# A change to a kernel

A Trainium2 kernel in raw Bass. Each change is traced through the code before it is run; then its result is given, and at the end why.

## The inputs

From the reference program:

~~~python
kernel_name = 'mk_gnn_ffn_d1_gnn_r8_32d505'
~~~

The reference program's inputs, by name, type and shape:

~~~text
x: float32 [6250, 256]
src: int32 [200000]
dst: int32 [200000]
edge_type_16: int32 [200000]
edge_weight1: float32 [200000, 1]
L0_gnn_weight: float32 [8, 256, 256]
L0_gnn_w_comp: float32 [16, 8]
L0_gnn_h_bias: float32 [256]
L0_gnn_loop_weight: float32 [256, 256]
L0_ffn_gate_w: float32 [256, 16]
L0_ffn_gate_b: float32 [16]
L0_ffn_w1: float32 [16, 256, 512]
L0_ffn_b1: float32 [16, 512]
L0_ffn_w2: float32 [16, 512, 256]
L0_ffn_b2: float32 [16, 256]
L0_ffn_gamma: float32 [256]
L0_ffn_beta: float32 [256]
~~~

## The kernel

This version passes the check below. Parts that the changes do not touch are left out, as marked.

~~~python
import numpy as np
import concourse.bass as bass
from concourse import mybir
from concourse.alu_op_type import AluOpType as ALU
F32 = mybir.dt.float32
BF16 = mybir.dt.bfloat16
I32 = mybir.dt.int32
ACT = mybir.ActivationFunctionType
AX = mybir.AxisListType
P = 128
N, H = 6250, 256
E = 200000
R, B = 16, 8
X, F, K = 16, 512, 2
EPS = 1e-5
HC, FC = H // P, F // P
WIN = 16
# ... lines 18 to 23 left out
NT2 = -(-NW // TW)
# ... lines 25 to 29 left out
NT = 2 * NT2
LANES = P // R
NBLK = 1568
# ... lines 33 to 45 left out
SC = -(-STEPS // CS) * CS
# ... lines 47 to 50 left out
assert sum(n for _, n, _ in CHUNK) == TURNS - FIRST and all(n % NS == 0 for _, n, _ in CHUNK) and FIRST % NS == 0
# ... lines 52 to 65 left out
CTL = 20
assert U <= 2 * NB - 1 and NWP % 2 == 0 and TW % 4 == 0 and WL % 4 == 0
RB = 56
GB = 14
ROWS = 8
AHEAD = 4
IB = 2 * (RB // GB)
EG = 2
CTL_PART = (84, 72, 64, 60)
assert NBLK % RB == 0 and RB % GB == 0 and RB % ROWS == 0 and AHEAD < ROWS and sum(CTL_PART) == TURNS and all(n % NS == 0 for n in CTL_PART)
assert all(t + n <= 8 * i <= TURNS for t, n, i in CHUNK)
# ... lines 77 to 83 stand in the diff
assert SLOTS % SB == 0 and SB % XS == 0 and SB % 2 == 0
def at_least_one(e, loaded, held):
    for to, of in zip(held, loaded):
        e.reg_alu(to, of, 1, ALU.max)
    return held
def clear_semaphores(nc):
# ... lines 90 to 110 left out
        self.eng, self.sem, self.base, self.n = eng, sem, 0, 0
    def add(self, ins):
        self.n += 1
        return ins.then_inc(self.sem, 1)
# ... lines 115 to 121 left out
def turns(e, n, body, ch=None):
# ... lines 123 to 131 left out
        ch.base, ch.n = base + n0 + i * per, 0
        body(i)
        assert ch.n == per
    ch.base, ch.n = base, n0 + n * per
def later(i):
    return not isinstance(i, int) or i > 0
# ... lines 138 to 149 left out
        self.ctl = dram("ctl_rows", (TURNS * CTL,), I32)
        self.pairs = dram("pair_rows", (TURNS,), I32)
# ... lines 152 to 156 left out
class EdgeBlocks:
    TYP, DST, WGT = range(3)
# ... lines 159 to 175 left out
XQ = [(q * 5, min(q * 5 + 5, NT2 - 1)) for q in range(5)]
def row_stats(e, xt, st, s_st, t0, t1):
    for t in range(t0, t1):
        for m in range(2):
            e.bn_stats(st[:, 2 * t + m, :], xt[:, t, m * H:(m + 1) * H]).then_inc(s_st, 1)
def edges_in(nc, d, x, src, dst, typ, wgt, unsorted, xt, s_x):
    from contextlib import ExitStack
    ctx = ExitStack()
    with ctx:
        def sb(name, shape, dt=F32):
            return ctx.enter_context(nc.sbuf_tensor(name, shape, dt))
        def sem(name):
            return ctx.enter_context(nc.semaphore(name))
# ... lines 189 to 191 left out
        st, mv = sb("st", [P, NT, 6]), sb("mv", [P, NT, 2])
        var, rstd, half, nmr = (sb(n, [P, NT]) for n in ("var", "rstd", "half", "nmr_x"))
        half_i = sb("half_i", [P, NT], I32)
        psF = ctx.enter_context(nc.psum_tensor("psF", [P, BANK], F32))
        s_pad, s_cp, s_in, s_d, s_rose, s_sum, s_xz = (sem(n) for n in ("pads", "copied", "dst_in", "dve", "rose", "summed", "x_zero"))
        s_st, s_nm = sem("x_stats"), sem("nmr")
# ... lines 198 to 201 left out
        def _(e):
# ... lines 203 to 215 left out
            e.wait_ge(s_st, NT)
# ... lines 217 to 226 left out
            e.tensor_scalar(nmr[:, :], nmr[:, :], -1.0, None, ALU.mult).then_inc(s_nm, 1)
# ... lines 228 to 235 left out
            e.wait_ge(s_sum, 1)
# ... lines 237 to 241 left out
        def _(e):
            e.wait_ge(s_rose, 1)
            e.matmul(psF[0:1, 0:1], rose[:, :], ones[:, :], start=True, stop=True).then_inc(s_sum, 1)
# ... lines 245 to 273 left out
def sort_edges(nc, d, src, dst, typ, wgt, unsorted, s_sent):
    from contextlib import ExitStack
    ctx = ExitStack()
    with ctx:
        def sb(name, shape, dt=F32):
            return ctx.enter_context(nc.sbuf_tensor(name, shape, dt))
        def sem(name):
            return ctx.enter_context(nc.semaphore(name))
        D = len(s_sent)
# ... lines 283 to 301 left out
        s_in, s_c, s_d, s_cnt, s_sum = sem("in"), sem("const"), sem("dve"), sem("counted"), sem("summed")
# ... lines 303 to 309 left out
        def _(e):
            with if_unsorted(e):
                for c, a in enumerate((src, dst, typ)):
                    e.dma_start(ids[:, c, :], a.rearrange("(p n) -> p n", p=EC)).then_inc(s_in, 16)
                e.dma_start(wf[:, :], wgt.rearrange("(p n) -> p n", p=EC)).then_inc(s_in, 16)
# ... lines 315 to 328 left out
        def _(e):
            with if_unsorted(e):
                e.iota(win_no[:, :], [[1, NW]], base=0, channel_multiplier=0, allow_small_or_imprecise_dtypes=True).then_inc(s_c, 1)
                e.iota(tri_i[:, :], [[1, EC]], base=0, channel_multiplier=-1, allow_small_or_imprecise_dtypes=True).then_inc(s_c, 1)
                with e.Fori(0, EL // D) as i:
                    for k in range(D):
                        e.wait_ge(s_rd, D * i + k + 1)
                        e.sem_inc(s_p, 1)
                        e.indirect_dma_start(d.rec, bass.IndirectOffsetOnAxis(ap=to[k][:, 0:1], axis=0), row[k][:, :], None).then_inc(s_sent[k], 16)
        @blk.tensor
        def _(e):
            with if_unsorted(e):
                e.wait_ge(s_cnt, 1)
                e.matmul(psC[0:EC, 0:NW], ones[:, :], place[:, :], start=True, stop=True)
                e.matmul(psB[0:EC, 0:NW], tri[:, :], place[:, :], start=True, stop=True).then_inc(s_sum, 1)
        @blk.vector
        def _(e):
            with if_unsorted(e):
# ... lines 347 to 363 left out
                e.wait_ge(s_sum, 1)
# ... lines 365 to 381 left out
                def columns(i):
                    for k in range(D):
# ... lines 384 to 386 left out
                        e.tensor_copy(row[k][:, :], rec[:, bass.ds(D * i + k, 1), :].rearrange("p i c -> p (i c)")).then_inc(s_rd, 1)
# ... lines 388 to 392 left out
def steps(nc, d, ident, tables, room, pairs, jcol, wcol, spread, srcT, xt, s_feat, w_comp, wcd, halfs, win_n):
    from contextlib import ExitStack
    ctx = ExitStack()
    with ctx:
        def sb(name, shape, dt=F32):
            return ctx.enter_context(nc.sbuf_tensor(name, shape, dt))
        def sem(name):
            return ctx.enter_context(nc.semaphore(name))
# ... lines 401 to 422 left out
        ps = [pb(f"psS{i}") for i in range(4)]
        psJ = pb("psJ")
        psR = [pb(f"psR{i}") for i in range(2)]
        s_sti, s_room, s_first = sem("start_i"), sem("room"), sem("first")
        s_c, s_d, s_st, s_sg, s_cnt, s_j, s_jc = (sem(n) for n in ("const", "dve", "started", "signed", "counted", "jrow", "jcol"))
# ... lines 428 to 432 left out
        def _(e):
# ... lines 434 to 445 left out
            with nc.allow_non_contiguous_dma("a word of every GB-th block"):
                e.dma_start(room[0:1, RB // GB - 1:RB // GB - 1 + NBLK // GB].unsqueeze(2), d.starts.rearrange("(o m g) -> o m g", o=1, g=GB)[:, :, 0:1]).then_inc(s_room, 16)
# ... lines 448 to 460 left out
        def _(e):
            def signs(k):
# ... lines 463 to 465 left out
                e.activation(signed[k % 2][:, :], step_no[0:EP, :], ACT.Sign, bias=start_n[:, i:i + 1]).then_inc(s_sg, 1)
# ... lines 467 to 471 left out
            e.activation(src_f[:, :], src[:, :], ACT.Copy, bias=float(N - 1), scale=-1.0).then_inc(s_srcf, 1)
            for k in range(2, len(SIGNED)):
                signs(k)
            for q in range(4):
                n = min(4, EB - 4 * q)
                e.wait_ge(s_col, q + 1)
                e.copy(srcT[:, :].rearrange("n (p i) -> n i p", i=EB)[:, 4 * q:4 * q + n, :], psR[q % 2][:, 0:n * EP].rearrange("n (i p) -> n i p", i=n)).then_inc(s_colr, 1)
        @blk.vector
        def _(e):
# ... lines 481 to 485 left out
            e.memset(room[:, :], 1).then_inc(s_sti, 1)
# ... lines 487 to 494 left out
            for k, i in enumerate(plain):
                if k >= 2:
                    e.wait_ge(s_cnt, plain[k - 2] + 1)
                e.tensor_scalar(started[k % 2][:, :], step_no[0:EP, :], start[:, i:i + 1], None, ALU.is_ge).then_inc(s_st, 1)
# ... lines 499 to 511 left out
        def _(e):
            e.wait_ge(s_d, 3)
            def started_sum(i):
# ... lines 515 to 518 left out
                else:
                    k = plain.index(i)
                    e.wait_ge(s_st, k + 1)
# ... lines 522 to 543 left out
def expand(nc, d, wcd, halfs, win_n, ident, tables, wend, pairs, jcol, wcol, spread, dstS, wgtS, coefS, s_got, s_feat, srcT, rows, s_row):
    from contextlib import ExitStack
    ctx = ExitStack()
    with ctx:
        def sb(name, shape, dt=F32):
            return ctx.enter_context(nc.sbuf_tensor(name, shape, dt))
        def sem(name):
            return ctx.enter_context(nc.semaphore(name))
        def pb(name):
            return [ctx.enter_context(nc.psum_tensor(f"{name}{i}", [P, BANK], F32)) for i in range(2)]
        GR = 8
        edge = [sb(f"edge{g}", [P, 3, P], I32) for g in range(GR)]
        typ, dst = ([edge[g][:, k, :] for g in range(GR)] for k in (EdgeBlocks.TYP, EdgeBlocks.DST))
        wgt = [edge[g][:, EdgeBlocks.WGT, :].bitcast(F32) for g in range(GR)]
# ... lines 558 to 583 left out
        s_js, s_cz, s_ctl = sem("js"), sem("ctl_ready"), sem("ctl")
# ... lines 585 to 595 left out
        def _(e):
# ... lines 597 to 599 left out
            def ahead(j):
                if j >= AHEAD:
                    e.wait_ge(s_row[(j - AHEAD) % ROWS], 16 * ((j - AHEAD) // ROWS + 1))
                e.indirect_dma_start(rows[:, j * H:(j + 1) * H], None, d.feat, bass.IndirectOffsetOnAxis(ap=srcT[:, j:j + 1], axis=0)).then_inc(s_row[j % ROWS], 16)
            for g in range(SG):
# ... lines 605 to 610 left out
                e.indirect_dma_start(edge[g % GR][:, :, :].rearrange("p k n -> p (k n)"), None, d.edges.rearrange("j k n -> j (k n)"),
                                     bass.IndirectOffsetOnAxis(ap=jcol[:, g:g + 1], axis=0)).then_inc(s_got[g % GR], 16)
# ... lines 613 to 620 left out
        def _(e):
# ... lines 622 to 625 left out
            e.dma_start(d.ctl.rearrange("(p n) -> p n", p=CP), rows_c[:, :, :].rearrange("p t c -> p (t c)")).then_inc(s_ctl, 16)
            e.dma_start(d.pairs.rearrange("(p n) -> p n", p=CP), rows_p[:, :, :].rearrange("p t c -> p (t c)")).then_inc(s_ctl, 16)
            e.wait_ge(s_ctl, 32)
            for q, n in enumerate(CTL_PART):
                t0 = sum(CTL_PART[0:q])
                e.dma_start(tables[32 * q:32 * q + 1, 0:n * CTL], d.ctl[t0 * CTL:(t0 + n) * CTL].rearrange("(o n) -> o n", o=1)).then_inc(s_ctl, 16)
            e.dma_start(pairs[:, 2:TURNS // 2 + 2, :].rearrange("o t c -> o (t c)"), d.pairs.rearrange("(o n) -> o n", o=1)).then_inc(s_ctl, 16)
            def coefs_out(n):
                e.wait_ge(s_co, n + 1)
                if n < NEAR:
                    e.dma_start(d.coef[:, 0:(NEAR * CS - LATE) * B], coefS[:, LATE * B:NEAR * CS * B]).then_inc(s_near, 16)
# ... lines 637 to 648 left out
        def _(e):
# ... lines 650 to 654 left out
            def group(g):
# ... lines 656 to 658 left out
                e.copy(wgtS[:, g * P:g * P + n], psT[g % 2][:, P:P + n]).then_inc(s_tc, 1)
# ... lines 660 to 665 left out
            for n in range(total):
# ... lines 667 to 672 left out
                if OP0 <= n < OP0 + EB:
# ... lines 674 to 678 left out
                    e.activation(opened[i % 2][:, :], win_no[0:EP, :], ACT.Sign, bias=win_n[:, i:i + 1]).then_inc(s_op, 1)
        @blk.tensor
        def _(e):
            def group(g):
# ... lines 683 to 687 left out
                e.transpose(psT[g % 2][:, P:2 * P], wgt[g % GR][:, :], ident[:, :]).then_inc(s_tp, 1)
# ... lines 689 to 718 left out
        def _(e):
# ... lines 720 to 795 left out
            ch(e.scalar_tensor_tensor(wend[:, 0:NWP // 2 - 1], second(win_no), float(EP * EB // 2), second(psN), ALU.add, ALU.add))
            ends = wend[:, 0:NWP // 2 - 1]
            ch(whole_turns(e, ch, ends, ends, ends))
            ch(e.memset(wend[:, NWP // 2 - 1:WPAD // 2], TURNS))
def moments(e, ch, st, mv, n):
    ch(e.tensor_tensor(mv[:, :, 0], st[:, :, 1], st[:, :, 4], ALU.add))
    ch(e.tensor_scalar(mv[:, :, 0], mv[:, :, 0], 0.5, None, ALU.mult))
    ch(e.tensor_tensor(mv[:, :, 1], st[:, :, 1], st[:, :, 4], ALU.subtract))
    ch(e.tensor_tensor(mv[:, :, 1], mv[:, :, 1], mv[:, :, 1], ALU.mult))
    ch(e.tensor_scalar(mv[:, :, 1], mv[:, :, 1], 0.25, None, ALU.mult))
    ch(e.tensor_tensor(st[:, :, 2], st[:, :, 2], st[:, :, 5], ALU.add))
    ch(e.scalar_tensor_tensor(mv[:, :, 1], st[:, :, 2], 1.0 / n, mv[:, :, 1], ALU.mult, ALU.add))
def identity(nc, ident, ident_i):
    with nc.semaphore("id_i") as s_i, nc.Block() as blk:
        @blk.gpsimd
        def _(e):
            e.iota(ident_i[:, :], [[1, P]], base=0, channel_multiplier=-1, allow_small_or_imprecise_dtypes=True).then_inc(s_i, 1)
        @blk.vector
# ... lines 814 to 820 stand in the diff
        def sb(name, shape, dt=F32):
            return ctx.enter_context(nc.sbuf_tensor(name, shape, dt))
        def sem(name):
            return ctx.enter_context(nc.semaphore(name))
        zero = sb("zero", [P, H])
        S = [sb(f"S{h}", [P, U * ZC]) for h in range(NS)]
# ... lines 827 to 835 left out
        mv = small[:, 12:16].rearrange("p (m k) -> p m k", m=2)
# ... lines 837 to 849 left out
        s_ft, s_xr, s_tile, s_gr, s_y, s_st = sem("ft_in"), sem("xr_in"), sem("tile_done"), sem("tile_read"), sem("y_done"), sem("rows_st")
# ... lines 851 to 855 left out
        def _(e):
            for c in range(HC):
                e.dma_start(wb[:, c, :, :], a["L0_gnn_weight"].rearrange("b (c p) o -> c p b o", p=P)[c, :, :, :]).then_inc(s_w, 16)
            e.dma_start(lw[:, :, :], a["L0_gnn_loop_weight"].rearrange("(c p) o -> p c o", p=P)).then_inc(s_w, 16)
            e.dma_start(hb[:, :], a["L0_gnn_h_bias"].partition_broadcast(P)).then_inc(s_w, 16)
            e.dma_start(choice[0][:, :], a["L0_ffn_gate_b"].partition_broadcast(P)).then_inc(s_gb, 16)
            e.dma_start(gw[:, :, :], a["L0_ffn_gate_w"].rearrange("(c p) e -> p c e", p=P)).then_inc(s_w, 16)
            def rows_in(i):
                for j in range(RB):
                    e.wait_ge(s_row[j % ROWS], i * (RB // ROWS * 16) + (j // ROWS + 1) * 16)
                    e.sem_inc(s_in, 1)
            i0 = 0
            for k, (t, n, i1) in enumerate(CHUNK):
# ... lines 869 to 872 left out
                e.dma_start(coefS[:, c], d.coef[:, c]).then_inc(s_late[k], 16)
# ... lines 874 to 877 left out
        def _(e):
            regs, room_held = ([e.alloc_register(f"{n}{q}") for q in range(IB)] for n in ("room", "room_held"))
            e.iota(choice[1][:, :], [[1, X]], base=-X, channel_multiplier=0, allow_small_or_imprecise_dtypes=True).then_inc(s_xno, 1)
            e.iota(node.rearrange("p (m n) -> p m n", m=2), [[1, 2], [2, WIN // 2]], base=0, channel_multiplier=0, allow_small_or_imprecise_dtypes=True).then_inc(s_node, 1)
            def blocks(group):
                if group % IB == 0 or group == EG:
                    i = group // IB
                    e.load(regs, room[0:1, i * IB:(i + 1) * IB])
# ... lines 886 to 889 left out
                for j in range(group * GB, (group + 1) * GB):
                    e.wait_ge(s_in, j - AHEAD + 1)
                    e.indirect_dma_start(rows[:, j % RB * H:(j % RB + 1) * H], None, d.feat, bass.IndirectOffsetOnAxis(ap=srcT[:, j:j + 1], axis=0)).then_inc(s_row[j % ROWS], 16)
            for group in range(EG, NBLK // GB):
                blocks(group)
        @blk.vector
# ... lines 896 to 914 stand in the diff
                e.wait_ge(s_st, 32 * tile1)
                ch(e.tensor_tensor(y[0:Q, :, :], psG[0:Q, :].rearrange("p (m f) -> p m f", m=2), hb[0:Q, :].unsqueeze(1).to_broadcast([Q, 2, H]), ALU.add))
                e.sem_inc(s_gr, 1)
                e.wait_ge(s_xr, 16 * tile1)
                ch(e.scalar_tensor_tensor(h[0:Q, :, :].rearrange(flat), y[0:Q, :, :].rearrange(flat), 0.0, h[0:Q, :, :].rearrange(flat), ALU.max, ALU.add))
                for m in range(2):
                    ch.add(e.bn_stats(st[0:Q, m, :], h[0:Q, m, :]))
                ch.wait()
                e.sem_inc(s_wt, 1)
# ... lines 924 to 930 stand in the diff
                ch(e.tensor_scalar(r.bitcast(I32), ri[0:Q, :], -1.0, float(0x5f3759df), ALU.mult, ALU.add))
                for _ in range(3):
                    ch(e.tensor_tensor(t, v, r, ALU.mult))
                    ch(e.tensor_tensor(t, t, r, ALU.mult))
# ... lines 935 to 941 stand in the diff
            regs, look_held = [e.alloc_register(f"look{k}") for k in range(2)], [e.alloc_register("look_held")]
            def look(i):
                e.load(regs, pairs[0:1, bass.ds(i, 1), :])
                with e.If(e.snap(regs[0], min_val=0, max_val=1)):
                    nodes(e.snap(at_least_one(e, regs[1:2], look_held)[0], min_val=1, max_val=NT2), P)
            def pair(i, t0, c0, h0):
# ... lines 948 to 950 left out
                e.tensor_tensor(both, dstS[:, bass.ds(turn * U, 2 * U)].unsqueeze(2).to_broadcast([P, 2 * U, WIN]),
                                node_h.unsqueeze(1).to_broadcast([P, 2 * U, WIN]), ALU.is_equal).then_inc(s_hot, 1)
                e.wait_ge(s_hot, turn + 1)
                e.tensor_tensor(both, both, wgtS[:, bass.ds(turn * U, 2 * U)].unsqueeze(2).to_broadcast([P, 2 * U, WIN]), ALU.mult).then_inc(s_hot, 1)
                for h in range(2):
# ... lines 956 to 959 left out
                    e.tensor_tensor(S[h0 + h][:, :].rearrange("p (s b n) -> p s b n", s=U, b=B), both[:, h * U:(h + 1) * U, :].unsqueeze(2).to_broadcast([P, U, B, WIN]),
                                    coefS[:, bass.ds((i * NS + (c0 + h0 + h)) * U * B, U * B)].rearrange("p (s b) -> p s b", b=B).unsqueeze(3).to_broadcast([P, U, B, WIN]),
# ... lines 962 to 986 left out
        def _(e):
# ... lines 988 to 995 left out
            def y_columns(base, n, turn, Q):
                e.wait_ge(s_y, turn)
# ... lines 998 to 1010 left out
            def f_columns(tile1, Q):
                e.wait_ge(s_ft, tile1 * 16)
                e.wait_ge(s_gr, tile1)
# ... lines 1014 to 1018 left out
            def tile_product(tile1, nw):
                e.wait_ge(s_w, 16 * (HC + 3))
                e.wait_ge(s_z, tile1 * (TW // 2) if nw == TW else (tile1 - 1) * (TW // 2) + nw // 2)
# ... lines 1022 to 1029 left out
                Q = nw * WIN // 2
# ... lines 1031 to 1045 left out
                e.wait_ge(s_fev, tile1)
# ... lines 1047 to 1079 left out
        def _(e):
            e.wait_ge(s_zr, 1)
            def features_in(t, Q):
                e.dma_start(fts[0:Q, :], d.feat[bass.ds(t * GN2, 2 * Q), :].rearrange("(p m) f -> p (m f)", m=2)).then_inc(s_ft, 16)
            def rows_in(t, nw):
                if nw == TW:
                    e.dma_start(h[:, :, :], a["x"][bass.ds(t * GN2, GN2), :].rearrange("(p m) f -> p m f", m=2)).then_inc(s_xr, 16)
                else:
                    e.dma_start(h[0:TAIL, :, :], a["x"][t * GN2:N, :].rearrange("(p m) f -> p m f", m=2)).then_inc(s_xr, 16)
            def rows_out(t, Q):
                for to, of in ((d.y[1:NPAD + 1, :], y), (d.h, h)):
                    e.dma_start(to[bass.ds(t * GN2, 2 * Q), :].rearrange("(p m) f -> p m f", m=2), of[0:Q, :, :]).then_inc(s_st, 16)
# ... lines 1092 to 1094 left out
            def columns_out(to, of, Q, done):
                if Q == P:
                    e.copy(to[:, :], of[:, :]).then_inc(done, 1)
                else:
                    e.copy(to[:, :].rearrange("p (c q) -> p c q", q=P)[:, :, 0:Q], of[:, :].rearrange("p (c q) -> p c q", q=P)[:, :, 0:Q]).then_inc(done, 1)
            def logits_out(base, n, t, Q):
                of = filled(base, n)
                e.copy(logit[0:Q, bass.ds(2 * t, 2), :].rearrange("p m e -> p (m e)"), of[0:Q, 0:2 * X]).then_inc(s_ev, 1)
            features_in(0, P)
            rows_in(0, TW)
            for to in (d.y, d.two):
                e.dma_start(to[0:1, :], zero[0:1, :]).then_inc(s_st, 16)
            regs, ends = ([e.alloc_register(f"{n}{k}") for k in range(TW // 2)] for n in ("end", "end_held"))
            def tiles(t, nw):
# ... lines 1109 to 1122 left out
                if later(t):
                    e.wait_ge(s_y, t + 1)
# ... lines 1125 to 1135 left out
                if later(t):
                    e.wait_ge(s_st, 32 * (t + 1))
# ... lines 1138 to 1143 left out
            e.wait_ge(s_y, NT2 + 1)
# ... lines 1145 to 1148 left out
            e.wait_ge(s_st, 32 * (NT2 + 1))
EARLY = NT - 6
def chosen(e, ch, logits, choice, work, t0, t1):
    gb, xno, best, hot, both = choice
    logit, tmp, pick = work
# ... lines 1154 to 1173 left out
def route(nc, choice, ident, w1, w2, logits, w1s, w2s, s_win, wgt, slot_x, at_rows):
    from contextlib import ExitStack
    ctx = ExitStack()
    with ctx:
        def sb(name, shape, dt=F32):
            return ctx.enter_context(nc.sbuf_tensor(name, shape, dt))
        def sem(name):
            return ctx.enter_context(nc.semaphore(name))
        gb, xno, best, hot, both = choice
        logit = sb("logit_b", [P, NT - EARLY, X])
        few = sb("few", [P, NT - EARLY, X])
        diff = sb("diff", [P, NT])
        sd = sb("sd2", [P, NT])
# ... lines 1187 to 1190 left out
        part = sb("part", [P, 1])
# ... lines 1192 to 1207 left out
        lo, hi, row = (sb(n, [P, NT, K]) for n in ("pos_lo", "pos_hi", "row_no"))
        GT = 5
        in_lane = [sb(f"in_lane{k}", [P, GT * K, P]) for k in range(2)]
        D = 4
# ... lines 1212 to 1224 left out
        Q = [(0, X // 2), (X // 2, X)]
# ... lines 1226 to 1244 left out
        def _(e):
            e.iota(lane[:, :], [[1, P]], base=0, channel_multiplier=0, allow_small_or_imprecise_dtypes=True).then_inc(s_c, 1)
            e.iota(part[:, :], [[0, 1]], base=0, channel_multiplier=1, allow_small_or_imprecise_dtypes=True).then_inc(s_c, 1)
# ... lines 1248 to 1251 left out
        def _(e):
# ... lines 1253 to 1260 left out
            e.matmul(psX[0:1, 0:P], sx[:, 0:1], ident[:, :], start=True, stop=True).then_inc(s_sxt, 1)
# ... lines 1262 to 1270 left out
        def _(e):
            e.wait_ge(s_df, 1)
            e.activation(sd[:, :], diff[:, :], ACT.Exp).then_inc(s_e, 1)
            e.wait_ge(s_hi, 1)
            for j in range(NT * K):
# ... lines 1276 to 1281 left out
                e.activation(off[n % 2][:, :], tile_no[:, :], ACT.Abs, bias=hi_n[:, t, k:k + 1]).then_inc(s_off, 1)
# ... lines 1283 to 1285 left out
                e.activation(tile_of(j), off[n % 2][:, :], ACT.Relu, bias=row[:, t, k:k + 1], scale=-32768.0).then_inc(s_tileA, 1)
        @blk.vector
        def _(e):
# ... lines 1289 to 1345 left out
            for j in range(NT * K):
# ... lines 1347 to 1357 left out
                e.tensor_scalar(tile_of(j), tile_no[:, :], hi[:, t, k:k + 1], row[:, t, k:k + 1], ALU.is_equal, ALU.mult).then_inc(s_tile, 1)
# ... lines 1359 to 1368 left out
def experts(nc, d, b1, b2, w1s, w2s, s_win, ident, slot_x, at_rows, s_in, s_out, kept):
    from contextlib import ExitStack
    ctx = ExitStack()
    with ctx:
        def sb(name, shape, dt=F32):
            return ctx.enter_context(nc.sbuf_tensor(name, shape, dt))
        def sem(name):
            return ctx.enter_context(nc.semaphore(name))
        def pb(name):
            return ctx.enter_context(nc.psum_tensor(name, [P, BANK], F32))
        b1r = sb("b1_rows", [X * FC, P])
        b1T = sb("b1T", [P, X * FC])
        b2b = sb("b2_b", [P, X * H])
        xs = [sb(f"xs{k}", [P, H]) for k in range(XS)]
        xT = [sb(f"xT{k}", [P, H]) for k in range(2)]
# ... lines 1384 to 1394 stand in the diff
        def _(e):
            e.dma_start(b1r[:, :], b1.rearrange("e (c p) -> (e c) p", p=P)).then_inc(s_b, 16)
            e.dma_start(b2b[:, :], b2.rearrange("e f -> (e f)").partition_broadcast(P)).then_inc(s_b2, 16)
            for s in s_win:
                e.wait_ge(s, 16 * (HC + FC))
                e.sem_inc(s_wx, 1)
            for t in range(HK):
                e.dma_start(kept[:, t, :], d.h[t * GN2:(t + 1) * GN2, :].rearrange("(p m) f -> p (m f)", m=2)).then_inc(s_kept, 16)
            e.wait_ge(s_kept, 16 * HK)
        def load_experts(e, at, n):
            e.load(n, slot_x[0:1, bass.ds(at, len(n))])
            return [e.snap(r, min_val=0, max_val=X - 1) for r in n]
        @blk.gpsimd
# ... lines 1408 to 1414 stand in the diff
                e.indirect_dma_start(d.two, bass.IndirectOffsetOnAxis(ap=at_rows[:, n + 4, 1:2], axis=0), os_[n % 2][:, :], None).then_inc(s_out[n % 2], 16)
            for n in range(XS + 2):
                fetch(n)
            for n in range(SLOTS):
                if n + XS + 2 < SLOTS + 2:
                    fetch(n + XS + 2)
# ... lines 1421 to 1423 left out
            for k in range(XS):
                e.wait_ge(s_in[k], 16 * len(range(k, SLOTS + 2, XS)))
        @blk.scalar
        def _(e):
            regs = [e.alloc_register(f"ax{k}") for k in range(SB)]
            e.wait_ge(s_b1, 1)
            def relu(n, k, wait, ex):
                e.wait_ge(s_h, n + 1)
                if wait:
                    e.wait_ge(s_o, n - 1)
                for c in range(FC):
                    last = e.activation(hT[k][:, c * P:(c + 1) * P], psH[k][:, c * P:(c + 1) * P], ACT.Relu, bias=b1T[:, bass.ds(ex * FC + c, 1)])
                last.then_inc(s_hc, 1)
            relu(0, 0, False, load_experts(e, 0, regs[0:1])[0])
            def slots(i):
                ex = load_experts(e, SB * i + 1, regs)
                for k in range(SB):
                    relu(SB * i + k + 1, (k + 1) % 2, later(i) or k >= 1, ex[k])
            turns(e, SLOTS // SB, slots)
        @blk.tensor
        def _(e):
            def x_tp(n, k, q, turn, wait):
                e.wait_ge(s_in[q], 16 * (turn + 1))
                if wait:
                    e.wait_ge(s_xc, n - 1)
                for c in range(HC):
                    last = e.transpose(psX[k][:, c * P:(c + 1) * P], xs[q][:, c * P:(c + 1) * P], ident[:, :])
                last.then_inc(s_xt, 1)
            def h_mm(n, k, wait):
                e.wait_ge(s_xc, n + 1)
                e.wait_ge(s_w1, n + 1)
                if wait:
                    e.wait_ge(s_hc, n - 1)
# ... lines 1457 to 1460 left out
                last.then_inc(s_h, 1)
            def o_mm(n, k, wait, ex):
                e.wait_ge(s_hc, n + 1)
                if wait:
                    e.wait_ge(s_oc, n - 1)
                for c in range(FC):
                    last = e.matmul(psO[k][:, 0:H], hT[k][:, c * P:(c + 1) * P], w2s[:, bass.ds(ex, 1), c, :].rearrange("p e f -> p (e f)"), start=(c == 0), stop=(c == FC - 1))
                last.then_inc(s_o, 1)
            regs = [e.alloc_register(f"ex{k}") for k in range(SB)]
            e.wait_ge(s_b, 16)
            e.transpose(psB[:, 0:X * FC], b1r[:, :], ident[0:X * FC, 0:X * FC]).then_inc(s_bt, 1)
            x_tp(0, 0, 0, 0, False)
            x_tp(1, 1, 1, 0, False)
            h_mm(0, 0, False)
            def slots(i):
                ex = load_experts(e, SB * i, regs)
                for k in range(SB):
                    n = SB * i + k
                    x_tp(n + 2, k % 2, (k + 2) % XS, SB // XS * i + (k + 2) // XS, True)
                    h_mm(n + 1, (k + 1) % 2, later(i) or k >= 1)
                    o_mm(n, k % 2, later(i) or k >= 2, ex[k])
            turns(e, SLOTS // SB, slots)
        @blk.vector
        def _(e):
            regs, part_held = [e.alloc_register(f"gx{k}") for k in range(SB + 2)], e.alloc_register("part_held")
            e.wait_ge(s_bt, 1)
            e.tensor_copy(b1T[:, :], psB[:, 0:X * FC]).then_inc(s_b1, 1)
            def copy_x(n, k, wait):
                e.wait_ge(s_xt, n + 1)
                if wait:
                    e.wait_ge(s_h, n - 1)
                e.tensor_copy(xT[k][:, :], psX[k][:, 0:H]).then_inc(s_xc, 1)
            def copy_w1(k, ex):
# ... lines 1494 to 1516 stand in the diff
        D = 5
        LAG = 2
        def sb(name, shape, dt=F32):
            return ctx.enter_context(nc.sbuf_tensor(name, shape, dt))
# ... lines 1521 to 1529 stand in the diff
        st = [sb(f"st3{k}", [P, 2, 6]) for k in range(D)]
        mv = [sb(f"mv3{k}", [P, 2, 2]) for k in range(D)]
# ... lines 1532 to 1539 stand in the diff
        def part(m):
            return slice(m * H, (m + 1) * H)
        def rows_of(t):
            return kept[:, t, :] if t < HK else hi[t % D][:, :]
        def rows_here(e, t):
            if t >= HK:
                e.wait_ge(s_hi[t % D], 16 * len(range(t % D + -(-(HK - t % D) // D) * D, t + 1, D)))
        def nodes_of(t):
            return TAIL if t == NT2 - 1 else P
        def pairs_of(rows, t, n):
            return rows[t * GN2:t * GN2 + 2 * n, :].rearrange("(p m) f -> p (m f)", m=2)
        @blk.sync
        def _(e):
            def load(t):
                k, n = t % D, nodes_of(t)
                if t >= HK:
                    e.dma_start(hi[k][0:n, :], pairs_of(d.h, t, n)).then_inc(s_hi[k], 16)
                e.dma_start(g[k][0:n, :], pairs_of(two, t, n)).then_inc(s_g[k], 16)
            for t in range(D):
                load(t)
# ... lines 1560 to 1574 stand in the diff
                for m in M:
# ... lines 1576 to 1595 stand in the diff
            for t in range(NT2):
                k = t % D
                if t >= D:
# ... lines 1599 to 1609 stand in the diff
            e.wait_ge(s_w, 32)
            def with_beta(t):
                k = t % D
# ... lines 1613 to 1637 stand in the diff
                for m in M:
                    last = e.bn_stats(st[k][:, m, :], ps[k][:, part(m)])
# ... lines 1640 to 1667 stand in the diff
                    stats(t)
                if t >= LAG:
                    scaled(t - LAG)
# ... lines 1671 to 1678 stand in the diff
        def sb(name, shape, dt=F32):
            return ctx.enter_context(nc.sbuf_tensor(name, shape, dt))
        def far(name, shape, dt=F32):
            return pre.enter_context(nc.sbuf_tensor(name, shape, dt, side="right"))
        def sem(name):
            return ctx.enter_context(nc.semaphore(name))
        words = [n * CTL for n in CTL_PART]
        own = [0, WPAD // 2, (RB + NBLK) // GB, TURNS + 4]
        tables = sb("tables", [97, max(n + k for n, k in zip(words, own))], I32)
        srcT = sb("srcT", [P, NBLK], I32)
        rows = sb("rows", [P, RB * H])
        dstS = sb("dstS", [P, SC], BF16)
        wgtS = sb("wgtS", [P, SC])
        s_x, s_feat, s_w = [sem(f"xt_in{q}") for q in range(len(XQ) + 1)], sem("feat_st"), sem("weights")
        ctl = [tables[32 * q:32 * q + 1, 0:n].rearrange("o (t c) -> o t c", c=CTL) for q, n in enumerate(words)]
        wend, room, pairs = (tables[32 * q:32 * q + 1, words[q]:words[q] + own[q]] for q in range(1, 4))
        pairs = pairs.rearrange("o (t c) -> o t c", c=2)
        with pre:
            xt = rows[:, 0:NT2 * 2 * H].rearrange("p (t f) -> p t f", t=NT2)
            wcd, halfs, win_n = far("wcd", [P, LANES * B]), far("halfs", [EP, P], BF16), far("win_neg", [EP, EB])
            jcol, wcol, spread = far("jcol", [P, SG], I32), far("wcol", [P, SG]), far("spread", [P, P * R], BF16)
            edges = (a["src"], a["dst"], a["edge_type_16"], a["edge_weight1"].rearrange("n o -> (n o)"))
            with nc.sbuf_tensor("unsorted", [1, 1], I32) as unsorted:
                edges_in(nc, d, a["x"], *edges, unsorted, xt, s_x)
                sort_edges(nc, d, *edges, unsorted, sent)
            steps(nc, d, ident, tables, room, pairs, jcol, wcol, spread, srcT, xt, s_feat, a["L0_gnn_w_comp"], wcd, halfs, win_n)
# ... lines 1705 to 1711 stand in the diff
    d = Scratch(nc)
    with ctx:
        def sb(name, shape, dt=F32):
            return ctx.enter_context(nc.sbuf_tensor(name, shape, dt))
        def sems(name, n):
# ... lines 1717 to 1729 stand in the diff
        at_rows = sb("at_rows", [P, SLOTS + 4, 2], I32)
        kept = sb("kept_h", [P, HK, 2 * H])
# ... lines 1732 to 1738 stand in the diff
MIRRORED = ("x", "src", "dst", "edge_type_16", "edge_weight1")
def kernel(**inputs):
    import numpy as _np
    import concourse.bacc as _bacc
    from concourse import mybir as _mybir
# ... lines 1744 to 1752 left out
~~~

## The check

Each version is built for the chip and then run in the instruction-level simulator with its race detector on. The run must end, and the outputs must be finite and agree with the reference within bounds. A version can fail by a data race, a semaphore race, a deadlock, NaN or inf, wrong values, a read of memory that it has not written, or a refusal by the build. The simulator fills memory that was never written with NaN and refuses most reads of bytes that still belong to an earlier tile.

## Change 1, to the kernel above

~~~diff
--- before.py
+++ after.py
@@ -77,7 +77,7 @@
 SLOTS = (N * K + X * (P - 1)) // P
 SLOTS += SLOTS % 2
 DUMP = K * (NPAD + 1)
-HK = 14
+HK = 13
 assert DUMP < 32768
 SB = 6
 XS = 3
@@ -814,7 +814,7 @@
         def _(e):
             e.wait_ge(s_i, 1)
             e.tensor_scalar(ident[:, :], ident_i[:, :], 0.0, None, ALU.is_equal)
-def graph_layer(nc, d, a, ctl, pairs, room, wend, srcT, dstS, wgtS, coefS, ident, wb, lw, hb, gw, s_w, logit, choice, mean, rstd, rows, s_row):
+def graph_layer(nc, d, a, ctl, pairs, room, wend, srcT, dstS, wgtS, coefS, ident, wb, lw, hb, gw, s_w, logit, choice, rows, s_row):
     from contextlib import ExitStack
     ctx = ExitStack()
     with ctx:
@@ -896,19 +896,16 @@
         def _(e):
             e.memset(zero[:, :], 0.0).then_inc(s_zr, 1)
             e.memset(logit[:, :, :], 0.0)
-            e.memset(mean[:, :], 0.0)
-            e.memset(rstd[:, :], 0.0)
             e.memset(y[:, :, :], 0.0).then_inc(s_y, 1)
             e.sem_inc(s_gr, 1)
             e.wait_ge(s_node, 1)
             e.tensor_copy(node_h, node).then_inc(s_node, 1)
             e.wait_ge(s_node, 2)
-            PER = 22
+            PER = 21
             e.sem_inc(s_dve, PER)
             def nodes(tile1, Q):
                 ch = Chain(e, s_dve)
                 ch.base = tile1 * PER
-                t2 = (tile1 - 1) * 2
                 flat = "p m f -> p (m f)"
                 e.wait_ge(s_w, 16 * (HC + 3))
                 e.wait_ge(s_tile, tile1)
@@ -924,7 +921,6 @@
                 for m in range(2):
                     ch.add(e.bn_aggr(mv[0:Q, m, :], st[0:Q, m, :]))
                 ch.wait()
-                ch.add(e.tensor_copy(mean[0:Q, bass.ds(t2, 2)], mv[0:Q, :, 0]))
                 ch(e.tensor_scalar(ve[0:Q, :], mv[0:Q, :, 1], EPS, None, ALU.add))
                 v, r, t = ve[0:Q, :], rr[0:Q, :], r0[0:Q, :]
                 ch(e.tensor_single_scalar(ri[0:Q, :], v.bitcast(I32), 1, ALU.arith_shift_right))
@@ -935,7 +931,6 @@
                     ch(e.tensor_scalar(t, t, -0.5, 1.5, ALU.mult, ALU.add))
                     ch(e.tensor_tensor(r, t, r, ALU.mult))
                 assert ch.n == PER
-                e.tensor_copy(rstd[0:Q, bass.ds(t2, 2)], r)
                 for m in range(2):
                     last = e.tensor_scalar(y[0:Q, m, :], h[0:Q, m, :], mv[0:Q, m, 0:1], rr[0:Q, m:m + 1], ALU.subtract, ALU.mult)
                 last.then_inc(s_y, 1)
@@ -1384,11 +1379,12 @@
         w1x = [sb(f"w1x{k}", [P, HC * F]) for k in range(2)]
         hT = [sb(f"hT{k}", [P, F]) for k in range(2)]
         os_ = [sb(f"os{k}", [P, H]) for k in range(2)]
+        xb = [sb(f"xb{k}", [P, H]) for k in range(XS)]
         psX, psH, psO = ([pb(f"{n}{k}") for k in range(2)] for n in ("psX", "psH", "psO"))
         psB = pb("psB1")
         s_b, s_b2, s_bt, s_b1, s_wx = (sem(n) for n in ("b", "b2", "b1_tp", "b1T", "w_come"))
         s_kept = sem("kept")
-        s_xt, s_xc, s_w1, s_h, s_hc, s_o, s_oc = (sem(n) for n in ("x_tp", "x_cp", "w1_cp", "h_mm", "h_relu", "o_mm", "o_cp"))
+        s_xt, s_xc, s_xb, s_w1, s_h, s_hc, s_o, s_oc = (sem(n) for n in ("x_tp", "x_cp", "x_plus_b2", "w1_cp", "h_mm", "h_relu", "o_mm", "o_cp"))
         EG = X // len(s_win)
         blk = ctx.enter_context(nc.Block())
         @blk.sync
@@ -1408,7 +1404,7 @@
         def _(e):
             def fetch(n):
                 if n >= XS:
-                    e.wait_ge(s_xt, n - XS + 1)
+                    e.wait_ge(s_xb, n - XS + 1)
                 e.indirect_dma_start(xs[n % XS][:, :], None, d.y, bass.IndirectOffsetOnAxis(ap=at_rows[:, n, 0:1], axis=0)).then_inc(s_in[n % XS], 16)
             def scatter(n):
                 e.wait_ge(s_oc, n + 1)
@@ -1494,23 +1490,31 @@
                 e.reg_alu(part_held, ex // EG + 1, 1, ALU.max)
                 e.wait_ge(s_wx, part_held)
                 e.tensor_copy(w1x[k][:, :], w1s[:, bass.ds(ex, 1), :, :].rearrange("p e c f -> p (e c f)")).then_inc(s_w1, 1)
+            def plus_b2(q, ex):
+                e.tensor_tensor(xb[q][:, :], xs[q][:, :], b2b[:, bass.ds(ex * H, H)], ALU.add).then_inc(s_xb, 1)
             ex = load_experts(e, 0, regs[0:2])
             for k in range(2):
                 copy_x(k, k, False)
                 copy_w1(k, ex[k])
             e.wait_ge(s_b2, 16)
+            for k in range(2):
+                plus_b2(k, ex[k])
             def slots(i):
                 ex = load_experts(e, SB * i, regs)
                 for j in range(SB):
                     n, k = SB * i + j, j % 2
                     copy_x(n + 2, k, True)
                     copy_w1(k, ex[2 + j])
+                    if later(i) or j >= 1:
+                        e.wait_ge(s_oc, SB * i + j)
+                    plus_b2((j + 2) % XS, ex[2 + j])
                     if later(i) or j >= 2:
                         e.wait_ge(s_out[k], 16 * (SB // 2 * i + j // 2))
+                    e.wait_ge(s_xb, n + 1)
                     e.wait_ge(s_o, n + 1)
-                    e.tensor_tensor(os_[k][:, :], psO[k][:, 0:H], b2b[:, bass.ds(ex[j] * H, H)], ALU.add).then_inc(s_oc, 1)
+                    e.tensor_tensor(os_[k][:, :], psO[k][:, 0:H], xb[j % XS][:, :], ALU.add).then_inc(s_oc, 1)
             turns(e, SLOTS // SB, slots)
-def combine(nc, d, kept, ident, mean, rstd, wgt, gamma, beta, out):
+def combine(nc, d, kept, ident, wgt, gamma, beta, out):
     from contextlib import ExitStack
     ctx = ExitStack()
     with ctx:
@@ -1521,9 +1525,8 @@
         def sems(name, n=D):
             return [ctx.enter_context(nc.semaphore(f"{name}{k}")) for k in range(n)]
         gm, bt = sb("gm", [P, H]), sb("bt", [P, H])
-        nmr = sb("nmr", [P, NT])
         eps = sb("eps", [P, 1])
-        hi, hb, y, a, o = ([sb(f"{n}{k}", [P, 2 * H]) for k in range(D)] for n in ("hi", "hbt", "yc", "ac", "oc"))
+        hi, hb, a, o = ([sb(f"{n}{k}", [P, 2 * H]) for k in range(D)] for n in ("hi", "hbt", "ac", "oc"))
         g = [sb(f"g{k}", [P, 2 * K * H]) for k in range(D)]
         dg = [sb(f"dg{k}", [P, 2 * K, P]) for k in range(D)]
         ps = [ctx.enter_context(nc.psum_tensor(f"psSum{k}", [P, BANK], F32)) for k in range(D)]
@@ -1532,8 +1535,8 @@
         sdv = [sb(f"sd3{k}", [P, 2]) for k in range(D)]
         rs = [sb(f"rs3{k}", [P, 2]) for k in range(D)]
         s_hi, s_g, s_st = sems("hi"), sems("g"), sems("st")
-        (s_w, s_y, s_dg, s_sum, s_bn, s_mv, s_sd, s_rs, s_a, s_hb, s_o, s_n) = (ctx.enter_context(nc.semaphore(n)) for n in
-                                                         ("gb", "y", "diagonal", "sum", "bn", "mv", "sd", "rs", "a", "hb", "o", "nmr"))
+        (s_w, s_dg, s_sum, s_bn, s_mv, s_sd, s_rs, s_a, s_hb, s_o, s_og, s_as, s_n) = (ctx.enter_context(nc.semaphore(n)) for n in
+                                                         ("gb", "diagonal", "sum", "bn", "mv", "sd", "rs", "a", "hb", "o", "o_pool", "a_scaled", "eps"))
         two = d.two[0:DUMP, :].rearrange("(n k) f -> n (k f)", k=K)[1:NPAD + 1, :]
         M = range(2)
         blk = ctx.enter_context(nc.Block())
@@ -1560,15 +1563,23 @@
                 if t == 1:
                     e.dma_start(gm[:, :], gamma.partition_broadcast(P)).then_inc(s_w, 16)
                     e.dma_start(bt[:, :], beta.partition_broadcast(P)).then_inc(s_w, 16)
-            for t in range(D, NT2):
-                e.wait_ge(s_hb, t - D + 1)
-                e.wait_ge(s_y, t - D + 1)
-                e.wait_ge(s_sum, t - D + 1)
-                load(t)
+            def rows_out(t):
+                k, n = t % D, nodes_of(t)
+                e.wait_ge(s_o, t + 1)
+                e.wait_ge(s_og, t + 1)
+                e.dma_start(pairs_of(out, t, n), o[k][0:n, :]).then_inc(s_st[k], 16)
+            for t in range(D, NT2 + D):
+                if t < NT2:
+                    e.wait_ge(s_hb, t - D + 1)
+                    e.wait_ge(s_sum, t - D + 1)
+                    load(t)
+                rows_out(t - D)
+            for k in range(D):
+                e.wait_ge(s_st[k], 16 * len(range(k, NT2, D)))
         @blk.scalar
         def _(e):
-            e.wait_ge(s_n, 2)
-            def rows_and_diagonals(t):
+            e.wait_ge(s_n, 1)
+            def diagonals(t):
                 k = t % D
                 if t >= D:
                     e.wait_ge(s_sum, t - D + 1)
@@ -1576,20 +1587,23 @@
                     for j in range(K):
                         last = e.activation(dg[k][:, m * K + j, :], ident[:, :], ACT.Copy, scale=wgt[:, 2 * t + m, j:j + 1])
                 last.then_inc(s_dg, 1)
-                rows_here(e, t)
-                for m in M:
-                    last = e.activation(y[k][:, part(m)], rows_of(t)[:, part(m)], ACT.Identity, bias=nmr[:, 2 * t + m:2 * t + m + 1], scale=rstd[:, 2 * t + m:2 * t + m + 1])
-                last.then_inc(s_y, 1)
             def deviation(t):
                 k = t % D
                 e.wait_ge(s_mv, t + 1)
                 if t >= D:
                     e.wait_ge(s_rs, t - D + 1)
                 e.activation(sdv[k][:, :], mv[k][:, :, 1], ACT.Sqrt, bias=eps[:, 0:1]).then_inc(s_sd, 1)
-            for t in range(NT2 + LAG):
+            def scaled_half(t):
+                k = t % D
+                e.wait_ge(s_a, t + 1)
+                e.wait_ge(s_rs, t + 1)
+                e.activation(a[k][:, part(1)], a[k][:, part(1)], ACT.Copy, scale=rs[k][:, 1:2]).then_inc(s_as, 1)
+            for t in range(NT2 + LAG + 1):
                 if t < NT2:
-                    rows_and_diagonals(t)
-                if t >= LAG:
+                    diagonals(t)
+                if t >= LAG + 1:
+                    scaled_half(t - LAG - 1)
+                if LAG <= t < NT2 + LAG:
                     deviation(t - LAG)
         @blk.tensor
         def _(e):
@@ -1599,11 +1613,9 @@
                     e.wait_ge(s_a, t - D + 1)
                 e.wait_ge(s_dg, t + 1)
                 e.wait_ge(s_g[k], 16 * (t // D + 1))
-                e.wait_ge(s_y, t + 1)
                 for m in M:
                     for j in range(K):
-                        e.matmul(ps[k][:, part(m)], dg[k][:, m * K + j, :], g[k][:, (m * K + j) * H:(m * K + j + 1) * H], start=(j == 0), stop=False)
-                    last = e.matmul(ps[k][:, part(m)], ident[:, :], y[k][:, part(m)], start=False, stop=True)
+                        last = e.matmul(ps[k][:, part(m)], dg[k][:, m * K + j, :], g[k][:, (m * K + j) * H:(m * K + j + 1) * H], start=(j == 0), stop=(j == K - 1))
                 last.then_inc(s_sum, 1)
         @blk.gpsimd
         def _(e):
@@ -1613,25 +1625,24 @@
                 rows_here(e, t)
                 if t >= D:
                     e.wait_ge(s_o, t - D + 1)
+                    e.wait_ge(s_og, t - D + 1)
                 e.tensor_tensor(hb[k][:, :].rearrange("p (m f) -> p m f", m=2), rows_of(t).rearrange("p (m f) -> p m f", m=2),
                                 bt[:, :].unsqueeze(1).to_broadcast([P, 2, H]), ALU.add).then_inc(s_hb, 1)
-            def rows_out(t):
-                k, n = t % D, nodes_of(t)
-                e.wait_ge(s_o, t + 1)
-                e.dma_start(pairs_of(out, t, n), o[k][0:n, :]).then_inc(s_st[k], 16)
-            for t in range(NT2 + LAG + 1):
+            def shifted(t, m):
+                k = t % D
+                e.wait_ge(s_hb, t + 1)
+                e.wait_ge(s_as, t + 1)
+                if t >= D:
+                    e.wait_ge(s_st[k], 16 * (t // D))
+                e.tensor_tensor(o[k][:, part(m)], a[k][:, part(m)], hb[k][:, part(m)], ALU.add).then_inc(s_og, 1)
+            for t in range(NT2 + LAG):
                 if t < NT2:
                     with_beta(t)
-                if t >= LAG + 1:
-                    rows_out(t - LAG - 1)
-            for k in range(D):
-                e.wait_ge(s_st[k], 16 * len(range(k, NT2, D)))
+                if t >= LAG:
+                    shifted(t - LAG, 1)
         @blk.vector
         def _(e):
             e.memset(eps[:, :], EPS).then_inc(s_n, 1)
-            e.tensor_tensor(nmr[:, :], mean[:, 0:NT], rstd[:, 0:NT], ALU.mult).then_inc(s_bn, 1)
-            e.wait_ge(s_bn, 1)
-            e.tensor_scalar(nmr[:, :], nmr[:, :], -1.0, None, ALU.mult).then_inc(s_n, 1)
             def stats(t):
                 k = t % D
                 e.wait_ge(s_sum, t + 1)
@@ -1640,28 +1651,28 @@
                 last.then_inc(s_bn, 1)
             def moments_of(t):
                 k = t % D
-                e.wait_ge(s_bn, t + 2)
+                e.wait_ge(s_bn, t + 1)
                 for m in M:
                     last = e.bn_aggr(mv[k][:, m, :], st[k][:, m, :])
                 last.then_inc(s_mv, 1)
             def scaled(t):
                 k = t % D
                 e.wait_ge(s_mv, t + 1)
+                if t >= D:
+                    e.wait_ge(s_og, t - D + 1)
                 for m in M:
                     last = e.scalar_tensor_tensor(a[k][:, part(m)], ps[k][:, part(m)], mv[k][:, m, 0:1], gm[:, :], ALU.subtract, ALU.mult)
                 last.then_inc(s_a, 1)
                 e.wait_ge(s_sd, t + 1)
                 e.reciprocal(rs[k][:, :], sdv[k][:, :]).then_inc(s_rs, 1)
-            def shifted(t):
+            def shifted(t, m):
                 k = t % D
                 e.wait_ge(s_a, t + 1)
                 e.wait_ge(s_rs, t + 1)
                 e.wait_ge(s_hb, t + 1)
                 if t >= D:
                     e.wait_ge(s_st[k], 16 * (t // D))
-                for m in M:
-                    last = e.scalar_tensor_tensor(o[k][:, part(m)], a[k][:, part(m)], rs[k][:, m:m + 1], hb[k][:, part(m)], ALU.mult, ALU.add)
-                last.then_inc(s_o, 1)
+                e.scalar_tensor_tensor(o[k][:, part(m)], a[k][:, part(m)], rs[k][:, m:m + 1], hb[k][:, part(m)], ALU.mult, ALU.add).then_inc(s_o, 1)
             e.wait_ge(s_w, 32)
             for t in range(NT2 + LAG):
                 if t < NT2:
@@ -1671,8 +1682,8 @@
                 if t < NT2:
                     moments_of(t)
                 if t >= LAG:
-                    shifted(t - LAG)
-def gnn(nc, d, a, ident, sent, got, s_row, logit, choice, mean, rstd):
+                    shifted(t - LAG, 0)
+def gnn(nc, d, a, ident, sent, got, s_row, logit, choice):
     from contextlib import ExitStack
     ctx, pre = ExitStack(), ExitStack()
     with ctx:
@@ -1705,7 +1716,7 @@
             coefS = sb("coefS", [P, NEAR * CS * B])
             expand(nc, d, wcd, halfs, win_n, ident, tables, wend, pairs, jcol, wcol, spread, dstS, wgtS, coefS, got, s_feat, srcT, rows, s_row)
         wb, lw, hb, gw = sb("wb", [P, HC, B, H]), sb("lw", [P, HC, H]), sb("hb", [P, H]), sb("gw", [P, HC, X])
-        graph_layer(nc, d, a, ctl, pairs, room, wend, srcT, dstS, wgtS, coefS, ident, wb, lw, hb, gw, s_w, logit, choice, mean, rstd, rows, s_row)
+        graph_layer(nc, d, a, ctl, pairs, room, wend, srcT, dstS, wgtS, coefS, ident, wb, lw, hb, gw, s_w, logit, choice, rows, s_row)
 def program(nc, a, out):
     from contextlib import ExitStack
     ctx = ExitStack()
@@ -1717,13 +1728,12 @@
             return [ctx.enter_context(nc.semaphore(f"{name}{k}")) for k in range(n)]
         ident = sb("ident", [P, P])
         logit = sb("logit", [P, NT + 2, X])
-        mean, rstd = sb("mean", [P, NT]), sb("rstd_h", [P, NT])
         choice = (sb("gb", [P, X]), sb("xno", [P, X]), [sb(f"best{k}", [P, NT]) for k in range(K)],
                   [sb(f"choice{k}", [P, NT, X]) for k in range(K)], sb("both", [P, X, NT], BF16))
         sent, got, s_row, s_xin, s_out, s_win = sems("sorted", 2), sems("got", 8), sems("row", ROWS), sems("x_in", XS), sems("x_out", 2), sems("w_in", 4)
         with nc.sbuf_tensor("ident_i", [P, P], F32) as ident_i:
             identity(nc, ident, ident_i)
-        gnn(nc, d, a, ident, sent, got, s_row, logit, choice, mean, rstd)
+        gnn(nc, d, a, ident, sent, got, s_row, logit, choice)
         clear_semaphores(nc)
         wgt = sb("wgt", [P, NT, K])
         slot_x = sb("slot_x", [1, SLOTS + 4], I32)
@@ -1732,7 +1742,7 @@
         with nc.sbuf_tensor("w1s", [P, X, HC, F], F32) as w1s, nc.sbuf_tensor("w2s", [P, X, FC, H], F32) as w2s:
             route(nc, choice, ident, a["L0_ffn_w1"], a["L0_ffn_w2"], logit, w1s, w2s, s_win, wgt, slot_x, at_rows)
             experts(nc, d, a["L0_ffn_b1"], a["L0_ffn_b2"], w1s, w2s, s_win, ident, slot_x, at_rows, s_xin, s_out, kept)
-        combine(nc, d, kept, ident, mean, rstd, wgt, a["L0_ffn_gamma"], a["L0_ffn_beta"], out)
+        combine(nc, d, kept, ident, wgt, a["L0_ffn_gamma"], a["L0_ffn_beta"], out)
 INPUTS = ["x", "src", "dst", "edge_type_16", "edge_weight1", "L0_gnn_weight", "L0_gnn_w_comp", "L0_gnn_h_bias",
           "L0_gnn_loop_weight", "L0_ffn_gate_w", "L0_ffn_gate_b", "L0_ffn_w1", "L0_ffn_b1", "L0_ffn_w2", "L0_ffn_b2",
           "L0_ffn_gamma", "L0_ffn_beta"]
~~~

### Trace

1. Hunks in order.
   - `HK` 14 to 13: `kept` is one 2 KiB tile smaller.
   - `graph_layer` loses `mean`, `rstd`, their memsets and copies; `PER` 22 to 21.
   - `experts` gains `xb` (3 tiles of 1 KiB) and `s_xb`; `fetch` gates on `s_xb` rather than `s_xt`; `plus_b2` adds b2 to `xs`; the output add reads `xb`.
   - `combine` drops `nmr`, `y`, `s_y`; adds `s_og`, `s_as`.
   - Stores move to sync.
   - Act scales half 1 of `a`; Pool adds `hb` to that half.
   - The identity matmul goes; `moments_of` waits t+1.
   - Signatures and allocations follow.

2. `PER`. The removed `ch.add(e.tensor_copy(mean...))` was one counted instruction; the `rstd` copy was not on the chain. 22 - 1 = 21, and `ch.base = tile1 * PER` with `e.sem_inc(s_dve, PER)` follows the constant. The following `ch(...)` had waited on both; `ch.wait()` after `bn_aggr` still stands before the `ve` write. Closed.

3. Does the mathematics still hold? Before: y + sum of w_j(o_j + b2). Now each row of `d.two` holds o_j + b2 + y, since `xs` is gathered from `d.y`, and the diagonals apply w_j. The two agree if w_0 + w_1 = 1. `diff` and `ACT.Exp` in `route` point to a two-way softmax; the line that writes `wgt` is left out. The old `y` used the same mean and rstd as the stored `d.y`. No contrary printed line exists.

4. Space in `experts`, bytes per partition.
   - Weights: 65536 + 65536.
   - Local: b1r 512, b1T 256, b2b 16384, xs 3072, xT 2048, w1x 8192, hT 4096, os 2048, xb 3072. With the weights, 170752.
   - Outer: ident 512, logit 3328, gb and xno 128, best 400, choice 6400, both 1600, wgt 400, slot_x 472, at_rows 944, kept 13 × 2048 = 26624. Sum 40808.
   - Total 211560. The Trainium skill's SBUF page gives about 208 KiB usable. About 1.2 KiB remains. The growth is 3072 - 2048 - 400 = 624; with `HK` 14 the total would exceed the limit, which explains 13.

5. `xs` reuse. `fetch(3)` waits `s_xb` ≥ 1. Does PE still read `xs[0]` then? `plus_b2(0)` follows `copy_x(0)` in the DVE queue, which waits `s_xt` ≥ 1, so the transpose is done. The same chain, PE waiting `s_in` and DVE waiting `s_xt`, orders the DMA landing before the DVE read. Both readers are covered.

6. `xb` reuse, three slots. At slot n DVE writes `xb[(n+2)%3]`, last read by the output add of slot n-1. `e.wait_ge(s_oc, SB * i + j)` waits for n increments, slots 0..n-1. n=0 writes `xb[2]` first. For n=1, `xb[0]` waits `s_oc` ≥ 1. For n=113, `xb[1]`, used by slot 112, waits 113. The read of `xb[j % XS]` waits `s_xb` ≥ n+1, increments of slots 0..n; SB = 6 is a multiple of 3, so the index agrees. b2 uses `ex[2 + j]`, the expert of slot n+2, after `e.wait_ge(s_b2, 16)`. The add has one PSUM input and one SBUF input, legal on VectorE.

7. Can Pool and DVE lock? Pool's `fetch(n+5)` wants `s_xb` ≥ n+3, given in DVE slot n before its `s_out` wait, which wants the scatter of slot n-2. That scatter follows `fetch(n+3)`, wanting n+1, given in slot n-2. The last `fetch(115)` wants 113; `s_xb` ends at 116. No cycle here.

8. `combine`, `hi` and `kept` with HK 13. t=13: k=3, start 3 + 2·5 = 13, count 1, wait 16. t=15: start 15, count 1. t=24: k=4, start 14, range 14, 19, 24, count 3, wait 48, and loads are 14, 19, 24. `hi` is now read only by Pool, and `load` waits `s_hb`. The tail fills 53 rows; `hi[4]` and `g[4]` keep finite rows of t=19.

9. PE. For each m, j=0 starts and j=1 stops. The start of m=1 clears bits of the bank, but half 0 has finished, and data stay, as the PSUM page of the Trainium skill says. `last` is m=1, j=1; reuse still waits `s_a`, after `stats` and `scaled` read the bank. `s_dg` and `s_g` waits remain.

10. DVE counts. The `nmr` product formerly gave `s_bn` one extra increment; t+2 becoming t+1 is therefore right: one increment per `stats`. `s_n` now gets one from the eps memset, and Act waits 1.

11. Tile `a`, half 1: DVE `scaled(t)` writes, Act scales in place after `s_a` and `s_rs`, Pool reads after `s_as`. DVE rewriting `a[k]` at t=5 waits `s_og` ≥ 1, so Pool, and before it Act, is done. `rs[k]` has a new reader, Act; the reciprocal of t=5 comes after that same `s_og` wait, which implies `scaled_half(0)` finished. Half 0 is read by DVE only, and Act touches disjoint bytes. `ACT.Copy` with a pointer scale is the form the diagonals use.

12. `hb[k]` and `o[k]`. `with_beta(5)` waits `s_o` ≥ 1 and `s_og` ≥ 1, both readers. The two `shifted` write disjoint halves of `o[k]`, each waiting `s_st[k]` ≥ 16·(t//5); at t=24 that is 64, stores 4, 9, 14, 19. `rows_out` waits both `s_o` and `s_og`. Only one store per `s_st[k]` is outstanding, since the next needs that wait first. Pool touches SBUF only.

13. Deadlock in `combine`. Pool trip 2 wants `s_as` ≥ 1: Act trip 3 gives it, after `deviation(0)` in trip 2 and DVE `scaled(0)` in DVE trip 2, which needs `s_sum` 3; tiles 0..4 load without waits. Sync at t=5 waits `s_hb` 1, `s_sum` 1, loads 5, then stores 0, needing DVE trip 2 and Pool trip 2. Middle, t=12: load 12 follows store 6, needing DVE trip 8 and Pool trip 8, which need loads up to 8 and Act trip 9, whose diagonals need `s_sum` 5. Last: Act trip 27 runs `scaled_half(24)`; Pool trip 26 uses it; sync stores 20..24. Every load depends only on earlier tiles.

14. Removed names: `y`, `nmr`, `s_y`, `mean`, `rstd` have no printed use left outside local names. The semaphores gained are two net.

15. Weighing: nothing found fails. The riskiest new access is Act's read of `rs[k]` and in-place write of `a[k]` against DVE's rewrite five tiles later, closed by `e.wait_ge(s_og, t - D + 1)`. The narrow space margin and the unseen `wgt` line are the residual risks. The forecast is a pass.

Verdict before the run: it passes the check (chance of passing: 88 in 100).

### Result

The version passed the check. It also gave the right result on a Trainium2 chip.

## Why change 1 passed

A near version failed with a data race:

~~~text
RaceCondition: Single-core race (core 0)
READ(hbt0) without proper synchronization with prior op WRITE(hbt0) which is Pool instruction #1839, but this READ is only synchronized with Pool instructions through #1838.
Prior Instruction I-21701 :  PL TensorTensor wait:S[gb]>=32 out=[dt.float32@hbt0_set:[[512, 128], [1, 512]]] in=[dt.float32@kept_h_set:[[6656, 128], [1, 512]], dt.float32@bt_set:[[256, 128], [0, 2], [1, 256]]] op=AluOpType.add  update:S[hb]++1
[cut]
~~~

From that version to this one:

~~~diff
--- before.py
+++ after.py
@@ -1631,4 +1631,5 @@
             def shifted(t, m):
                 k = t % D
+                e.wait_ge(s_hb, t + 1)
                 e.wait_ge(s_as, t + 1)
                 if t >= D:
~~~

The easiest place to break is Pool's read of its own tile. `with_beta(t)` writes all of `hb[k]` and increments `s_hb`. Two trips later, on the same queue, Pool's `shifted(t, 1)` reads `hb[k][:, part(1)]`. The line that keeps it right is `e.wait_ge(s_hb, t + 1)` in that function.

The near version lacks only that line, and failed at READ(hbt0) after the Pool TensorTensor that waits S[gb]>=32, reads `kept` and `bt` and increments S[hb]: `with_beta(0)`. The other wait does not stand in for it. `s_as` comes from Act's `scaled_half`, which waits `s_a` and `s_rs`; DVE gives both for tile t in `scaled(t)`, before its own `shifted(t, 0)` waits `s_hb` for that tile. So Pool #1839 is one past what the reader had observed, #1838.

The rule, from the message, is that Pool's queue order does not order a later Pool read after a Pool write. The Trainium skill's GPSIMD page gives the chip hazard for partitions written by a different core. Here write and read both start at partition 0, so each core reads its own partitions, and that page does not show harm on the chip. The near version on the chip: not run.

Before this change only DVE read `hb`, protected by the `s_hb` wait in its `shifted`.

The trace in hindsight. No step is in error. Steps 11 to 13 carried the forecast for `combine`, and steps 5 to 7 for `experts`. Step 12, however, checked `hb[k]` only for reuse by `with_beta(5)`; Pool's read of its own earlier write, and the `s_hb` wait in Pool's `shifted` that closes it, were never tested. Step 15 therefore named `a[k]` and `rs[k]` as riskiest, while the near run broke on `hb`.

Step 3 rested on the unprinted `wgt` line, step 4 on the printed tensors alone, and step 7 on the unprinted call of `scatter`. The passing result settles that the weights, the space of 211560 bytes counted and that order serve in this version.

To carry over. When a Pool instruction is added that reads a tile an earlier Pool instruction wrote, look for a wait on that writer's own semaphore, and check whether the other waits reach that same tile or only an earlier one.
